# A change to a kernel

A Trainium2 kernel in Tile for eight cores. Each change is traced through the code before it is run; then its result is given, and at the end why.

## The inputs

From the reference program:

~~~python
kernel_name = 'mk_adj_resnorm_d2_adj_r2_e39ee8'
~~~

The reference program's inputs, by name, type and shape, before any split over the cores:

~~~text
x: bfloat16 [4096, 128]
adj: bfloat16 [4096, 4096]
L0_gnn_d_list: bfloat16 [3, 4096]
L0_gnn_weight: bfloat16 [128, 128]
L0_gnn_filt: bfloat16 [3, 4096]
L0_gnn_bias: bfloat16 [128]
L1_gnn_W_in: bfloat16 [128, 128]
L1_gnn_W_out: bfloat16 [128, 128]
~~~

## The kernel

This version passes the check below.

~~~python
from contextlib import ExitStack
import concourse.bass as bass
from concourse import mybir
from concourse.replica_groups import get_cc_xor_peer_info
from concourse.masks import make_identity
F32 = mybir.dt.float32
BF = mybir.dt.bfloat16
ACTF = mybir.ActivationFunctionType
ALU = mybir.AluOpType
AX = mybir.AxisListType
ET = mybir.EngineType
GROUPS = [list(range(8))]
EPS = 1e-5
def input_shard_spec():
    return {}
def kernel(tc, ins, outs):
    nc = tc.nc
    x, adj = ins["x"], ins["adj"]
    w0, wi, wo = ins["L0_gnn_weight"], ins["L1_gnn_W_in"], ins["L1_gnn_W_out"]
    dl, fl, bias = ins["L0_gnn_d_list"], ins["L0_gnn_filt"], ins["L0_gnn_bias"]
    out = outs[0]
    adj_own = adj.rearrange("(q c b a e) j -> c q b a e j", q=4, c=8, b=2, a=32, e=2)
    x_own = x.rearrange("(q c b a e) f -> c q a b (e f)", q=4, c=8, b=2, a=32, e=2)
    x_all = x.rearrange("(q w a e) f -> q a w (e f)", q=4, w=16, a=32, e=2)
    dl_own = dl.rearrange("r (q c s) -> c (r q) s", q=4, c=8)
    fl_own = fl.rearrange("r (q c s) -> c (r q) s", q=4, c=8)
    out_v = out.rearrange("(q c b a e) f -> b q a c (e f)", q=4, c=8, b=2, a=32, e=2)
    with (
        tc.sbuf_pool(name="sb", bufs=1) as sb,
        tc.sbuf_pool(name="tmp", bufs=3) as tmp,
        tc.psum_pool(name="ps", bufs=1) as ps,
    ):
        def bank(n, shape=(128, 512), dt=F32):
            return ps.tile(list(shape), dt, name=f"bank{n}", tag=f"bank{n}")
        L = [
            [sb.tile([128, 4, 1024 // n], BF, name=f"L{k}_{g}") for g in range(n)] for k, n in enumerate((1, 1, 1, 2))
        ]
        fill = sb.tile([128, 512], BF, name="fill")
        AT = sb.tile([128, 16, 16, 32], F32, name="AT")
        AN = sb.tile([128, 4, 4096], BF, name="AN")
        X = sb.tile([128, 16, 258], BF, name="X")
        XO = sb.tile([128, 4, 128], BF, name="XO")
        Tm = [sb.tile([128, 128], BF, name=f"Tm{k}") for k in range(4)]
        Tall = [sb.tile([128, 8, 128], BF, name=f"Tall{k}") for k in range(4)]
        X1b = [sb.tile([128, 130], BF, name=f"X1b{k}") for k in range(4)]
        X1T = [sb.tile([128, 2, 128], BF, name=f"X1T{h}") for h in range(2)]
        Ym = [sb.tile([128, 2, 128], BF, name=f"Ym{h}") for h in range(2)]
        Yall = [sb.tile([128, 8, 2, 128], BF, name=f"Yall{h}") for h in range(2)]
        Qp = [sb.tile([128, 8, 130], BF, name=f"Qp{q}") for q in range(4)]
        Qall = [sb.tile([128, 8, 130], BF, name=f"Qall{q}") for q in range(4)]
        QT = sb.tile([128, 4, 4, 32], BF, name="QT")
        W0 = sb.tile([128, 128], BF, name="W0")
        WI = sb.tile([128, 128], BF, name="WI")
        WO = sb.tile([128, 128], BF, name="WO")
        BI = sb.tile([1, 128], BF, name="BI")
        ones1 = sb.tile([1, 128], BF, name="ones1")
        ones12 = sb.tile([12, 1], F32, name="ones12")
        ident = sb.tile([128, 128], BF, name="ident")
        D = sb.tile([12, 128], BF, name="D")
        FL = sb.tile([12, 128], BF, name="FL")
        V = sb.tile([12, 128], F32, name="V")
        V2 = sb.tile([12, 2, 2, 4, 32], F32, name="V2")
        M4 = sb.tile([12, 4], F32, name="M4")
        S = sb.tile([128, 4], F32, name="S")
        G = [sb.tile([128, 256], BF, name=f"G{h}") for h in range(2)]
        Z = [sb.tile([128, 128], F32, name=f"Z{k}") for k in range(3)]
        eps = sb.tile([128, 1], F32, name="eps")
        dmy = sb.tile([128, 1], F32, name="dmy")
        dg = sb.tile([128, 4, 2], F32, name="dg")
        rdeg = sb.tile([128, 4], F32, name="rdeg")
        Fm = [sb.tile([128, 2, 128], BF, name=f"Fm{b}") for b in range(2)]
        Fall = [sb.tile([128, 8, 2, 128], BF, name=f"Fall{b}") for b in range(2)]
        Y = [sb.tile([128, 128], F32, name=f"Y{k}") for k in range(4)]
        ATb = AT[:].rearrange("p w k c -> p w (k c)").bitcast(BF).rearrange("p w (i e) -> p w e i", e=2)
        def recip_deg(dst, deg, n):
            z = tmp.tile([128, n], F32, name="z")
            g = tmp.tile([128, n], F32, name="g")
            nc.vector.tensor_scalar(out=z[:], in0=deg, scalar1=0.0, scalar2=None, op0=ALU.is_le)
            nc.vector.scalar_tensor_tensor(out=g[:], in0=deg, scalar=0.0, in1=z[:], op0=ALU.max, op1=ALU.add)
            nc.vector.reciprocal(out=dst, in_=g[:])
        def ln_stats(srcs):
            st = tmp.tile([128, 2, 6], F32, name="st")
            mv = tmp.tile([128, 2, 2], F32, name="mv")
            sd = tmp.tile([128, 2], F32, name="sd")
            for m in range(2):
                nc.vector.bn_stats(out=st[:, m, :], in_=srcs[m])
            for m in range(2):
                nc.vector.bn_aggr(out=mv[:, m, :], in_=st[:, m, :])
            nc.scalar.activation(out=sd[:], in_=mv[:, :, 1], func=ACTF.Sqrt, bias=eps[:])
            return mv, sd
        def ln_apply(srcs, dsts, mv, sd):
            rs = tmp.tile([128, 2], F32, name="rs")
            nm = tmp.tile([128, 1], F32, name="nm")
            nc.vector.reciprocal(out=rs[:], in_=sd[:])
            nc.vector.scalar_tensor_tensor(
                out=nm[:], in0=mv[:, 1, 0:1], scalar=-1.0, in1=rs[:, 1:2], op0=ALU.mult, op1=ALU.mult
            )
            nc.vector.tensor_scalar(
                out=dsts[0], in0=srcs[0], scalar1=mv[:, 0, 0:1], scalar2=rs[:, 0:1], op0=ALU.subtract, op1=ALU.mult
            )
            nc.scalar.activation(out=dsts[1], in_=srcs[1], func=ACTF.Identity, scale=rs[:, 1:2], bias=nm[:])
        with ExitStack() as stack:
            stack.enter_context(
                tc.manual_schedule(engines={ET.PE, ET.DVE, ET.Activation, ET.SP, ET.Pool})
            )
            nc.vector.memset(X[:, :, 0:1], 1.0)
            nc.vector.memset(X[:, :, 257:258], 1.0)
            nc.vector.memset(eps[:], EPS)
            for q in range(3):
                nc.scalar.dma_start(out=X[32 * q : 32 * q + 32, :, 1:257], in_=x_all[q])
            nc.gpsimd.memset(fill[:], 0.0)
            for b in range(2):
                nc.vector.memset(Fall[b][:], 0.0)
            cc = stack.enter_context(
                tc.collective(
                    replica_groups=GROUPS,
                    shared_outs=[t[:] for t in (*Tall, *Yall, *Qall, *Fall)],
                    sems=14,
                )
            )
            sems = cc.sems
            n_sent = [0]
            def send(dst, src, **pattern):
                sem = sems[n_sent[0]]
                n_sent[0] += 1
                inc = cc.remote_dma_broadcast_einops(dst[:], src, remote_sem=sem, **pattern)
                cc.wait_inc(sem, inc, acquire=[dst[:]])
            def keep_warm(n, b):
                junk = bank(b)
                for _ in range(n):
                    nc.tensor.matmul(junk[:], lhsT=fill[:, 0:128], rhs=fill[:], start=True, stop=True)
            def to_rank0(arm, r):
                chip = arm.logical - arm.logical % 8
                return get_cc_xor_peer_info(chip + r, r, node_id_4=arm.node_id_4)
            def gather(dst, src):
                sem = sems[n_sent[0]]
                n_sent[0] += 1
                for arm in tc.SwitchCoreId([ET.Pool]):
                    me = arm.logical % 8
                    peer = to_rank0(arm, me)
                    cc.remote_dma(
                        dst[:, me],
                        src[:],
                        remote_sem=sem,
                        pid=peer.peer_pid,
                        routing_id=peer.peer_routing_id,
                        dma_engine_mask=peer.peer_dma_mask,
                    )
                    if me == 0:
                        inc = sum(to_rank0(arm, r).peer_dma_mask.bit_count() for r in range(8))
                        cc.wait_inc(sem, inc, acquire=[dst[:]])
            pid_s = nc.sync.partition_id()
            nc.sync.dma_start(out=D[:], in_=dl_own[bass.ds(pid_s, 1)].rearrange("o r s -> (o r) s"))
            nc.sync.dma_start(out=FL[:], in_=fl_own[bass.ds(pid_s, 1)].rearrange("o r s -> (o r) s"))
            def load_cols(k):
                n = 1024 // len(L[k])
                for g, tile in enumerate(L[k]):
                    for q in range(4):
                        j0 = 1024 * q + n * g
                        nc.sync.dma_start(
                            out=tile[32 * q : 32 * q + 32, :, :],
                            in_=adj_own[bass.ds(pid_s, 1), :, k // 2, :, k % 2, j0 : j0 + n].rearrange(
                                "o q a j -> a (o q) j"
                            ),
                        )
            load_cols(0)
            nc.sync.dma_start(out=X[96:128, :, 1:257], in_=x_all[3])
            nc.scalar.activation(out=dmy[:], in_=eps[:], func=ACTF.Sqrt, bias=eps[:])
            for k in (1, 2, 3):
                load_cols(k)
            def load_rows(h, b, q):
                nc.sync.dma_start(
                    out=AN[32 * q : 32 * q + 32, 2 * b : 2 * b + 2, 2048 * h : 2048 * h + 2048],
                    in_=adj_own[bass.ds(pid_s, 1), q, b, :, :, 2048 * h : 2048 * h + 2048].rearrange(
                        "o a e j -> (o a) e j"
                    ),
                )
            for q in range(3):
                load_rows(0, 0, q)
            make_identity(nc, ident[:])
            pid_g = nc.gpsimd.partition_id()
            nc.gpsimd.dma_start(out=BI[:], in_=bias[:].unsqueeze(0))
            nc.gpsimd.tensor_copy(
                out=XO[:].rearrange("p (b e) f -> p b (e f)", b=2), in_=X[:, bass.ds(2 * pid_g, 2), 1:257]
            )
            nc.vector.memset(ones1[:], 1.0)
            nc.vector.memset(ones12[:], 1.0)
            for k in range(4):
                nc.vector.memset(X1b[k][:, 128:130], 1.0)
            for q in range(4):
                nc.vector.memset(Qp[q][:, :, 129:130], 0.0)
            nc.vector.tensor_reduce(
                out=M4[:], in_=ident[0:12, 0:12].rearrange("p (r q) -> p q r", r=3), axis=AX.X, op=ALU.add
            )
            nc.vector.tensor_tensor(out=V[:], in0=D[:], in1=D[:], op=ALU.mult)
            nc.vector.tensor_tensor(out=V[:], in0=V[:], in1=FL[:], op=ALU.mult)
            for q in range(4):
                nc.vector.tensor_scalar(
                    out=V2[:, :, :, q, :],
                    in0=V[:].rearrange("p (b a e) -> p b e a", b=2, e=2),
                    scalar1=M4[:, q : q + 1],
                    scalar2=None,
                    op0=ALU.mult,
                )
            keep_warm(12, 4)
            sps = bank(2, (128, 4))
            for k in range(4):
                nc.tensor.matmul(
                    sps[:, k : k + 1],
                    lhsT=V2[:, k // 2, k % 2].rearrange("p q a -> p (q a)"),
                    rhs=ones12[:],
                    start=True,
                    stop=True,
                )
            nc.vector.tensor_copy(out=S[:], in_=sps[:])
            keep_warm(9, 4)
            ups = [None, None]
            n_mm = [0, 0]
            def pass2(k, lo, hi, cores=range(8)):
                h = lo // 256
                if ups[h] is None:
                    ups[h] = bank(2 + 2 * h, (128, 256))
                for c in cores:
                    nc.tensor.matmul(
                        ups[h][:, lo - 256 * h : hi - 256 * h],
                        lhsT=Tall[k][:, c, :],
                        rhs=ATb[:, 2 * c + k // 2, k % 2, lo:hi],
                        start=(n_mm[h] == 0),
                        stop=(k == 3 and c == 7),
                        skip_group_check=True,
                    )
                    n_mm[h] += 1
            def pass1(k, acc, w0, w1):
                for w in range(w0, w1):
                    for e in range(2):
                        nc.tensor.matmul(
                            acc[:, e : e + 129],
                            lhsT=ATb[:, w, e, 128 * k : 128 * k + 128],
                            rhs=X[:, w, 129 * e : 129 * e + 129],
                            skip_group_check=True,
                            start=(w == 0 and e == 0),
                            stop=(w == 15 and e == 1),
                        )
            def col_slice(k, j0):
                n = 1024 // len(L[k])
                return L[k][j0 // n][:, :, j0 % n : j0 % n + 256]
            acc = None
            zps = [bank(n, (128, 128)) for n in (3, 5, 6, 7)]
            for k in range(4):
                for wq in range(4):
                    nc.vector.transpose(
                        out=AT[:, 4 * wq : 4 * wq + 4, 4 * k : 4 * k + 4, :].rearrange("p w k c -> p k w c"),
                        in_=col_slice(k, 256 * wq)
                        .bitcast(F32)
                        .rearrange("p q (w a) -> p q w a", a=32),
                    )
                acc = bank(k % 2)
                pass1(k, acc, 0, 8)
                if k == 3:
                    pass2(0, 128, 256)
                pass1(k, acc, 8, 16)
                if k == 0:
                    for m in range(4):
                        nc.tensor.matmul(zps[m][:], lhsT=ident[:], rhs=XO[:, m, :], start=True, stop=False)
                        nc.tensor.matmul(zps[m][:], lhsT=ones1[:], rhs=BI[:], start=False, stop=False)
                elif k == 1:
                    keep_warm(3, 4)
                elif k == 2:
                    pass2(0, 0, 128)
                nc.scalar.activation(out=Tm[k][:], in_=acc[:, 1:129], func=ACTF.Copy, scale=S[:, k : k + 1])
                send(Tall[k], Tm[k][:], repeat="R p f -> S p R f")
                if k == 2:
                    nc.gpsimd.dma_start(out=W0[:], in_=w0[:, :])
                    nc.gpsimd.dma_start(out=WI[:], in_=wi[:, :])
                    nc.gpsimd.dma_start(out=WO[:], in_=wo[:, :])
                nc.scalar.copy(out=dg[:, k, :], in_=acc[:, 0:258].rearrange("p (t s) -> p s t", s=129)[:, 0, :])
            nc.scalar.copy(out=AN[96:128, 0, 0:1], in_=Tm[3][96:128, 0:1])
            load_rows(0, 0, 3)
            for q in range(4):
                load_rows(0, 1, q)
            for b in range(2):
                for q in range(4):
                    load_rows(1, b, q)
            pass2(1, 0, 256)
            pass2(2, 0, 256)
            pass2(0, 256, 512)
            pass2(3, 0, 256)
            def evac_update(h):
                nc.scalar.copy(out=G[h][:], in_=ups[h][:])
            def add_update(h):
                for m in range(2):
                    nc.tensor.matmul(
                        zps[2 * h + m][:], lhsT=G[h][:, 128 * m : 128 * m + 128], rhs=W0[:], start=False, stop=True
                    )
            zs = [[zps[2 * h + m][:] for m in range(2)] for h in range(2)]
            x1s = [[X1b[2 * h + m][:, 0:128] for m in range(2)] for h in range(2)]
            evac_update(0)
            pass2(1, 256, 512, range(4))
            add_update(0)
            pass2(1, 256, 512, range(4, 8))
            pass2(2, 256, 512)
            pass2(3, 256, 512)
            ln_apply(zs[0], x1s[0], *ln_stats(zs[0]))
            evac_update(1)
            def p3out(units, ks):
                for k in ks:
                    for q, c0, t in units:
                        for c in range(c0, min(c0 + 3, 8)):
                            nc.tensor.matmul(
                                t[:, c - c0, :],
                                lhsT=AN[:, k, 1024 * q + 128 * c : 1024 * q + 128 * c + 128],
                                rhs=X1b[k][:, 0:129],
                                start=(k == 0 and c == c0),
                                stop=(k == 3),
                                skip_group_check=True,
                            )
            def p3out_units(q):
                return [
                    (q, c0, bank(n, (128, 3, 129)))
                    for c0, n in zip((0, 3, 6), ((0, 1, 2), (5, 4, 6), (0, 1, 2), (3, 7, 5))[q])
                ]
            def p3out_send(units):
                for q, c0, t in units:
                    n = min(3, 8 - c0)
                    if c0 == 3:
                        nc.vector.tensor_copy(out=Qp[q][:, c0 : c0 + n, 0:129], in_=t[:, 0:n, :])
                    else:
                        nc.scalar.copy(out=Qp[q][:, c0 : c0 + n, 0:129], in_=t[:, 0:n, :])
                send(Qall[q], Qp[q][:], rearrange="R p S f -> S p R f")
            def y_transpose(h):
                tp = bank(3 + 4 * h, (128, 2, 128), BF)
                for m in range(2):
                    nc.tensor.transpose(tp[:, m, :], X1b[2 * h + m][:, 0:128], ident[:])
                if h:
                    nc.vector.tensor_copy(out=X1T[h][:], in_=tp[:])
                else:
                    nc.scalar.copy(out=X1T[h][:], in_=tp[:])
            def y_send(h):
                yp = bank(3 + 4 * h, (128, 2, 128))
                for m in range(2):
                    nc.tensor.matmul(yp[:, m, :], lhsT=X1T[h][:, m, :], rhs=WI[:], start=True, stop=True)
                if h:
                    nc.vector.tensor_copy(out=Ym[h][:], in_=yp[:])
                else:
                    nc.scalar.copy(out=Ym[h][:], in_=yp[:])
                send(Yall[h], Ym[h][:], repeat="R p k f -> S p R k f")
            y_transpose(0)
            u0 = p3out_units(0)
            p3out(u0, (0,))
            add_update(1)
            ln_apply(zs[1], x1s[1], *ln_stats(zs[1]))
            dgs = tmp.tile([128, 4], F32, name="dgs")
            nc.vector.tensor_reduce(out=dgs[:], in_=dg[:], axis=AX.X, op=ALU.add)
            recip_deg(rdeg[:], dgs[:], 4)
            p3out(u0, (1,))
            y_send(0)
            u1 = p3out_units(1)
            p3out(u1[:2], (0, 1))
            y_transpose(1)
            p3out(u0, (2, 3))
            p3out_send(u0)
            y_send(1)
            p3out(u1[:2], (2, 3))
            p3out(u1[2:], range(4))
            p3out_send(u1)
            u2 = p3out_units(2)
            p3out(u2, range(4))
            p3out_send(u2)
            qs = sb.tile([128, 4, 129], F32, name="qs")
            qn = sb.tile([128, 4, 128], BF, name="qn")
            def qsum(q):
                nc.vector.tensor_reduce(
                    out=qs[:, q, :], in_=Qall[q][:, :, 0:129].rearrange("p r f -> p f r"), axis=AX.X, op=ALU.add
                )
            def qscale(q0):
                rc = tmp.tile([128, 2], F32, name="rc")
                recip_deg(rc[:], qs[:, q0 : q0 + 2, 128], 2)
                for q in (q0, q0 + 1):
                    nc.vector.tensor_scalar(
                        out=qn[:, q, :], in0=qs[:, q, 0:128], scalar1=rc[:, q - q0 : q - q0 + 1], scalar2=None, op0=ALU.mult
                    )
            qsum(0)
            u3 = p3out_units(3)
            p3out(u3, range(4))
            p3out_send(u3)
            accs = {}
            def p3in(k, lo=0, hi=4):
                if lo == 0:
                    accs[k] = bank((4, 6, 0, 1)[k], (128, 128))
                acc = accs[k]
                n = 8 * lo
                for k2 in range(lo, hi):
                    for c in range(8):
                        nc.tensor.matmul(
                            acc[:],
                            lhsT=ATb[:, 2 * c + k2 // 2, k2 % 2, 128 * k : 128 * k + 128],
                            rhs=Yall[k2 // 2][:, c, k2 % 2, :],
                            start=(n == 0),
                            stop=(n == 31),
                        )
                        n += 1
                if hi == 4 and k < 3:
                    nc.scalar.activation(out=Z[k][:], in_=acc[:], func=ACTF.Copy, scale=rdeg[:, k : k + 1])
            def qtrans(q):
                tq = bank((2, 3, 7, 3)[q], (128, 128), BF)
                nc.tensor.transpose(tq[:], qn[:, q, :], ident[:])
                (nc.vector.tensor_copy if q == 3 else nc.scalar.copy)(
                    out=QT[:, :, q, :].rearrange("f (b e) a -> f b e a", b=2),
                    in_=tq[:].rearrange("f (b a e) -> f b e a", b=2, e=2),
                )
            ops = {k: t[:, k % 3, :] for t, ks in ((bank(5, (128, 3, 128)), (0, 1, 2)), (bank(2, (128, 1, 128)), (3,))) for k in ks}
            keep = sb.tile([128, 128], F32, name="keep")
            def tail_keep():
                for k in range(4):
                    nc.tensor.matmul(
                        ops[k],
                        lhsT=ident[:],
                        rhs=X1b[k][:, 0:128],
                        start=(k % 3 == 0),
                        stop=False,
                        skip_group_check=True,
                    )
            def tail_sum():
                for k in range(4):
                    nc.tensor.matmul(
                        ops[k],
                        lhsT=QT[:, k].rearrange("f q a -> f (q a)"),
                        rhs=WO[:],
                        start=False,
                        stop=True,
                        skip_group_check=True,
                    )
                nc.scalar.copy(out=keep[:], in_=ops[3])
            def tail_stats(ks):
                n = len(ks)
                st = tmp.tile([128, n, 6], F32, name=f"tst{n}")
                mv = tmp.tile([128, n, 2], F32, name=f"tmv{n}")
                sd = tmp.tile([128, n], F32, name=f"tsd{n}")
                for k in ks:
                    if k < 3:
                        nc.vector.tensor_tensor(out=Y[k][:], in0=Z[k][:], in1=ops[k], op=ALU.add)
                    else:
                        nc.vector.scalar_tensor_tensor(
                            out=Y[k][:], in0=accs[k][:], scalar=rdeg[:, k : k + 1], in1=keep[:], op0=ALU.mult, op1=ALU.add
                        )
                for m, k in enumerate(ks):
                    nc.vector.bn_stats(out=st[:, m, :], in_=Y[k][:])
                for m in range(n):
                    nc.vector.bn_aggr(out=mv[:, m, :], in_=st[:, m, :])
                nc.scalar.activation(out=sd[:], in_=mv[:, :, 1], func=ACTF.Sqrt, bias=eps[:])
                return mv, sd
            def tail_scale(ks, mv, sd, act):
                n = len(ks)
                rs = tmp.tile([128, n], F32, name=f"trs{n}")
                nm = tmp.tile([128, n], F32, name=f"tnm{n}")
                nc.vector.reciprocal(out=rs[:], in_=sd[:])
                if act:
                    nc.vector.scalar_tensor_tensor(
                        out=nm[:], in0=mv[:, :, 0], scalar=-1.0, in1=rs[:], op0=ALU.mult, op1=ALU.mult
                    )
                for m, k in enumerate(ks):
                    dst = Fm[k // 2][:, k % 2, :]
                    if k in act:
                        nc.scalar.activation(
                            out=dst, in_=Y[k][:], func=ACTF.Identity, scale=rs[:, m : m + 1], bias=nm[:, m : m + 1]
                        )
                    else:
                        nc.vector.tensor_scalar(
                            out=dst,
                            in0=Y[k][:],
                            scalar1=mv[:, m, 0:1],
                            scalar2=rs[:, m : m + 1],
                            op0=ALU.subtract,
                            op1=ALU.mult,
                        )
            qsum(1)
            qscale(0)
            qsum(2)
            qsum(3)
            qscale(2)
            p3in(0)
            p3in(1)
            for q in range(2):
                qtrans(q)
            tail_keep()
            p3in(2, 0, 3)
            for q in range(2, 4):
                qtrans(q)
            p3in(2, 3, 4)
            tail_sum()
            p3in(3)
            st01 = tail_stats((0, 1))
            st2 = tail_stats((2,))
            tail_scale((0, 1), *st01, (1,))
            gather(Fall[0], Fm[0])
            tail_scale((2,), *st2, (2,))
            tail_scale((3,), *tail_stats((3,)), ())
            gather(Fall[1], Fm[1])
            for h in range(2):
                for q in range(4):
                    (nc.scalar if h and q % 2 else nc.sync).dma_start(
                        out=out_v[h, q], in_=Fall[h][32 * q : 32 * q + 32, :, :, :].rearrange("p c e f -> p c (e f)")
                    )
~~~

## The check

Each version is built for the chip and then run in the instruction-level simulator with its race detector on. The run must end, and the outputs must be finite and agree with the reference within bounds. A version can fail by a data race, a semaphore race, a deadlock, NaN or inf, wrong values, a read of memory that it has not written, or a refusal by the build. The simulator fills memory that was never written with NaN and refuses most reads of bytes that still belong to an earlier tile. Tile gives a tile its slot at its first write; tiles of one tag take their slots in the order in which the code first writes them, while other ready work may be reordered; a deadlock over slots is found when the kernel is built. The race detector takes semaphore waits and drains, with what follows from them, as order. Queue order serves between TensorE's matmuls and transposes, except in the row-tile case below; on another engine it does not order a compute instruction's write after an earlier compute instruction's read, whatever the distance. It also counts as data races, when nothing orders them, two engines on one PSUM bank and 32-partition quadrant, reads included; two matmuls from different row tiles of one tiling mode into one bank and quadrant; and two Pool instructions in which different Q7 cores both read or both write the same 16 partitions, the cores being counted from each operand's start partition. A wait on an engine's compute instruction covers its earlier compute instructions. Most reads of SBUF or PSUM bytes last written under another tensor's name are refused, padding included.

## Change 1, to the kernel above

~~~diff
--- before.py
+++ after.py
@@ -255,18 +255,28 @@
                         .rearrange("p q (w a) -> p q w a", a=32),
                     )
                 acc = bank(k % 2)
-                pass1(k, acc, 0, 8)
-                if k == 3:
+                if k == 2:
+                    pass1(k, acc, 0, 8)
+                    pass2(0, 0, 128, range(4))
+                    pass1(k, acc, 8, 12)
+                    pass2(0, 0, 128, range(4, 8))
+                    pass1(k, acc, 12, 16)
                     pass2(0, 128, 256)
-                pass1(k, acc, 8, 16)
+                elif k == 3:
+                    pass1(k, acc, 0, 8)
+                    pass2(0, 256, 384)
+                    pass2(1, 0, 256)
+                    pass1(k, acc, 8, 12)
+                    pass2(1, 256, 384, range(4))
+                    pass1(k, acc, 12, 16)
+                else:
+                    pass1(k, acc, 0, 16)
                 if k == 0:
                     for m in range(4):
                         nc.tensor.matmul(zps[m][:], lhsT=ident[:], rhs=XO[:, m, :], start=True, stop=False)
                         nc.tensor.matmul(zps[m][:], lhsT=ones1[:], rhs=BI[:], start=False, stop=False)
                 elif k == 1:
-                    keep_warm(3, 4)
-                elif k == 2:
-                    pass2(0, 0, 128)
+                    keep_warm(3, 7)
                 nc.scalar.activation(out=Tm[k][:], in_=acc[:, 1:129], func=ACTF.Copy, scale=S[:, k : k + 1])
                 send(Tall[k], Tm[k][:], repeat="R p f -> S p R f")
                 if k == 2:
@@ -281,9 +291,10 @@
             for b in range(2):
                 for q in range(4):
                     load_rows(1, b, q)
-            pass2(1, 0, 256)
+            pass2(1, 256, 384, range(4, 8))
+            pass2(0, 384, 512)
+            pass2(1, 384, 512)
             pass2(2, 0, 256)
-            pass2(0, 256, 512)
             pass2(3, 0, 256)
             def evac_update(h):
                 nc.scalar.copy(out=G[h][:], in_=ups[h][:])
@@ -295,10 +306,9 @@
             zs = [[zps[2 * h + m][:] for m in range(2)] for h in range(2)]
             x1s = [[X1b[2 * h + m][:, 0:128] for m in range(2)] for h in range(2)]
             evac_update(0)
-            pass2(1, 256, 512, range(4))
+            pass2(2, 256, 512, range(4))
             add_update(0)
-            pass2(1, 256, 512, range(4, 8))
-            pass2(2, 256, 512)
+            pass2(2, 256, 512, range(4, 8))
             pass2(3, 256, 512)
             ln_apply(zs[0], x1s[0], *ln_stats(zs[0]))
             evac_update(1)
~~~

### Trace

1. The diff, hunk by hunk.
- Loop over `k`: `pass1` is now split per `k`. For k=2, `pass2(0, 0, 128)` moves inside `pass1` in two halves of cores, and `pass2(0, 128, 256)` moves up from k=3. For k=3, `pass2(0, 256, 384)`, `pass2(1, 0, 256)` and half of `pass2(1, 256, 384)` move in. These touch `ups[0]` (tag bank2), `ups[1]` (tag bank4), `Tall[0]`, `Tall[1]`, `ATb` and `n_mm`.
- In the `k == 1` arm, `keep_warm(3, 4)` becomes `keep_warm(3, 7)`: its junk tile moves from tag bank4 to tag bank7.
- After the loop: the other half of `pass2(1, 256, 384)`, then `pass2(0, 384, 512)` and `pass2(1, 384, 512)`, replace `pass2(1, 0, 256)` and `pass2(0, 256, 512)`.
- Around `add_update(0)`: `pass2(2, 256, 512)` is split in two core halves where `pass2(1, 256, 512)` was.

2. `pass1` coverage. For k=0 and k=1 it is `pass1(k, acc, 0, 16)`. For k=2 and k=3 it is 0..8, 8..12, 12..16. Start fires at w=0, e=0 and stop at w=15, e=1, once each. `acc` alternates between bank 0 and bank 1, and the inserted `pass2` matmuls write other banks, so no foreign `first_mm` falls into an open `acc` group. Every w is covered.

3. Does any moved `pass2` read `ATb` columns before they are written? At trip k the transposes write `AT[:, ..., 4*k : 4*k + 4, :]`, which is 4 x 32 fp32 words, or 128 values of i in `ATb`: i from 128k to 128k+127.
- At k=2, `pass2(0, 0, 128)` and `pass2(0, 128, 256)` read the blocks of trips 0 and 1.
- At k=3, `pass2(0, 256, 384)` and `pass2(1, 256, 384, range(4))` read the block of trip 2, and `pass2(1, 0, 256)` reads trips 0 and 1.
- Columns 384..511 are read only after the loop.

All reads follow their writer in code order, so Tile tracks the dependency.

4. Are the received tiles there? `Tall[0]` is sent at the end of trip 0 and `Tall[1]` at the end of trip 1, each by `send(Tall[k], ...)`, whose `cc.wait_inc(sem, inc, acquire=[dst[:]])` names the destination. The first read of `Tall[0]` is now in the middle of trip 2 and that of `Tall[1]` in trip 3. No core needs to pass those reads to make the sends they wait for, so there is no cycle between cores. Semaphore order is unaltered, because the order of `send` calls is.

5. Sums and flags in `ups`.
- For h=0: sender block 0 columns 0..127 (cores 0..3, then 4..7), block 0 columns 128..255, block 1 columns 0..255 in trip 3, then blocks 2 and 3 after the loop. Each (block, core, column) appears once.
- For h=1: block 0 at 256..383 and 384..511; block 1 at 256..383 (cores 0..3 in the loop, 4..7 after) and 384..511; block 2 at 256..511 in two halves; block 3. All appear once.

`start=(n_mm[h] == 0)` holds for the first matmul of each h only. It clears the bits of the whole bank, as the Trainium skill's PSUM page states for `first_mm`. Columns first reached later find clear bits and overwrite, so the values are right. `evac_update(0)` still follows `pass2(3, 0, 256)`.

6. `ups` slots. `ups[0]` is `bank(2)`, after `sps`, whose reader `nc.vector.tensor_copy(out=S[:], in_=sps[:])` comes earlier and waits on no later PE work. `ups[1]` is `bank(4)`, first written in trip 3. The earlier bank4 tiles are the junk tiles of `keep_warm(12, 4)` and `keep_warm(9, 4)`, which have no readers and end with their own matmuls. That slot frees in time.

7. The new junk tile in tag bank7. Who holds bank7 at that moment? `zps = [bank(n, (128, 128)) for n in (3, 5, 6, 7)]` gives `zps[3]` the tag bank7. The pool is `tc.psum_pool(name="ps", bufs=1)`, so the tag has one slot. In trip 0 the m=3 matmul `nc.tensor.matmul(zps[m][:], lhsT=ident[:], rhs=XO[:, m, :], start=True, stop=False)` is `zps[3]`'s first write and takes that slot. In trip 1, `junk = bank(b)` with b=7 creates another tile of the tag, and its first matmul needs the slot.

8. When does `zps[3]` end? Later accesses are `add_update(1)`, which runs `zps[2 * h + m]` with h=1, m=1, and then `ln_stats(zs[1])` and `ln_apply(zs[1], ...)`, which read `zps[3]`. They all stand after `y_transpose(0)`, far behind trip 1. A tile's release depends on all its accessors, so the bank7 slot is free only after those.

9. Could the scheduler move the three junk matmuls behind `add_update(1)`? The body runs under `tc.manual_schedule(engines={ET.PE, ET.DVE, ET.Activation, ET.SP, ET.Pool})`, so PE keeps the written order, and the junk matmuls come before `add_update(1)` on that engine. Even with freedom to move, the next bank7 user, `y_transpose(1)`, is not reached until then, but the written PE order already settles it: junk waits for `zps[3]`'s release, the release waits for the `add_update(1)` matmuls, and those sit behind junk on PE. That is a cycle on one core, regardless of timing.

10. Might junk simply share the bytes and overwrite `zps[3]`'s seed? The slot is held by a live tile and `junk` is a separate tile under the same tag, so Tile makes it wait. The old `keep_warm(3, 4)` found tag bank4 free at that point because `ups[1]` was not yet written; bank 7 has no such gap.

11. The remaining places: `pass2(2, 256, 512, range(4))` before `add_update(0)` gives PE work while `evac_update(0)` copies bank 2. It writes bank 4 only, so no collision arises. `add_update(0)` writes banks 3 and 5 as earlier.

12. Weighing: regrouping `pass2` holds in coverage, flags, columns and arrivals. The one fault is `keep_warm(3, 7)`, which asks for the single bank7 slot while `zps[3]` still has PE accesses behind it. It occurs on every schedule and would be met when the kernel is built, as a deadlock over slots. The forecast is a deadlock.

Verdict before the run: it deadlocks (chance of passing: 3 in 100).

### Result

The version deadlocked.

~~~text
concourse.bass_interp.DeadlockException: Deadlock detected!
Tile bank7_357 (needed by I-358, InstMatmult from kernel.py::131) is waiting for a slot of tag 'bank7' (without tag= or offset=, a tile's tag is its name) of pool 'ps' (bufs=1); all of that tag's slots are held by bank7_270.
If the tiles on a line above must be live at the same time, raise bufs= for their tag or give some of them another tag.
Core 0, ins I-359, InstMatmult from kernel.py::131 deadlocked waiting for instruction I-358, InstMatmult from kernel.py::131 to start in instruction I-359
Core 0, ins I-360, InstMatmult from kernel.py::131 deadlocked waiting for instruction I-359, InstMatmult from kernel.py::131 to start in instruction I-360
Core 0, ins I-370, InstMatmult from kernel.py::236 deadlocked waiting for instruction I-360, InstMatmult from kernel.py::131 to start in instruction I-370
Core 0, ins I-371, InstMatmult from kernel.py::236 deadlocked waiting for instruction I-370, InstMatmult from kernel.py::236 to start in instruction I-371
Core 0, ins I-372, InstMatmult from kernel.py::236 deadlocked waiting for instruction I-371, InstMatmult from kernel.py::236 to start in instruction I-372
Core 0, ins I-374, InstMatmult from kernel.py::236 deadlocked waiting for instruction I-372, InstMatmult from kernels/tile_own_2
~~~

## Trying a fix

Steps 7 to 9 found this fault. `bank7_357`, needed by I-358, is the junk tile of `keep_warm(3, 7)`; the holder `bank7_270` is `zps[3]`. I-359 and I-360 are its other two matmuls. Tag bank4 is free there, as step 10 says. The message is cut.

~~~diff
--- before.py
+++ after.py
@@ -277,5 +277,5 @@
                         nc.tensor.matmul(zps[m][:], lhsT=ones1[:], rhs=BI[:], start=False, stop=False)
                 elif k == 1:
-                    keep_warm(3, 7)
+                    keep_warm(3, 4)
                 nc.scalar.activation(out=Tm[k][:], in_=acc[:, 1:129], func=ACTF.Copy, scale=S[:, k : k + 1])
                 send(Tall[k], Tm[k][:], repeat="R p f -> S p R f")
~~~

In trip 1 the earlier junk tiles of tag bank4 have no readers, and `ups[1]` is first written in trip 3, so the slot changes hands in PE order. All regrouped `pass2` calls stay. The remaining risk is a fault hidden behind the build's deadlock, in the early reads of `Tall[1]` or in the sums of `ups[1]`; a recount gives each block, core and column once, so the risk is small. Chance of passing: 93 in 100.

The patched version passed the check.

The patched version passed, so the slot deadlock is gone and the regrouped `pass2` calls passed along with it; it was not run on a chip. The run tests no hunk alone. The patch cures the fault and gives up only the junk tile's move to tag bank7. Tag bank2 would be another place: in trip 1 `sps` has had its last read, and `ups[0]` is first written in trip 2.

## Why change 1 failed

The deciding rule comes from the message and from the check's description: tiles of one tag wait for that tag's slots, in the order in which the code first writes them, and `bufs=1` gives the tag one slot. A tile whose later accesses stand behind the waiting write on the same manually scheduled engine can never hand its slot over. Before the change, the trip 1 junk used tag bank4, whose earlier tiles were all finished.

On a chip. The build stops while the instructions are being ordered, so no program exists and nothing reaches a chip.

The trace in hindsight. The forecast was right. Step 9 decided it: `zps[3]` still has PE accesses written behind the junk matmuls, so the slot cannot be released first. Steps 7 and 8 supply the holder and its last readers. The patched version keeps the regrouped `pass2` calls and differs in the `keep_warm` bank alone, so the doubts about columns, arrivals, `n_mm` flags and the bank2 and bank4 slots (steps 3 to 6) did not show as faults in the check.

To carry over. When a scratch PSUM tile is moved to another tag of a `bufs=1` pool, list every tile of that tag that is first written before the scratch tile and find all its accesses; if one of them stands after the scratch tile's first write on the same manually scheduled engine, or waits on any engine for work that stands there, the build deadlocks.
